# Setup path for the small weights (contiguous loads, repetition and PE transposes in place of strided DMAs) and the placement of the second x prefetch of each batch

A Trainium2 kernel in raw Bass, reviewed for correctness before it was run.

## The reference

~~~python
import numpy as np
import jax
import jax.numpy as jnp
def _softmax(x, axis=-1):
    return jax.nn.softmax(x, axis=axis)
def _gelu(x):
    return jax.nn.gelu(x, approximate=True)
def _silu(x):
    return jax.nn.silu(x)
def _sigmoid(x):
    return jax.nn.sigmoid(x)
def _layernorm(x, axis=-1, eps=1e-5):
    m = jnp.mean(x, axis=axis, keepdims=True)
    v = jnp.var(x, axis=axis, keepdims=True)
    return (x - m) / jnp.sqrt(v + eps)
def _scatter_add(tgt, idx, src, axis=0):
    return tgt.at[idx].add(src)
def _segment_sum(src, seg, n):
    return jax.ops.segment_sum(src, seg, n)
kernel_name = 'mk_conv_preact_d2_conv_nhwc1024_6090da'
def setup_inputs(seed: int = 0):
    np.random.seed(seed)
    _w = jnp.asarray
    def _rec_inputs():
        import jax
        import jax.numpy as jnp
        _gk = jax.random.key(seed)
        x = -0.0003929 + 0.9999 * jax.random.normal(jax.random.fold_in(_gk, 1), (4, 64, 64, 1024), jnp.float32)
        return x
    x = _rec_inputs()
    def _L0_conv_setup():
        import jax, jax.numpy as jnp
        import numpy as np
        import math
        NUM_HEADS = 8
        FDIM = 64
        NUM_BUCKETS = 32
        MAX_DISTANCE = 128
        def _relative_position_bucket(rel_pos, num_buckets=NUM_BUCKETS, max_distance=MAX_DISTANCE):
            nb = num_buckets // 2
            ret = (rel_pos >= 0).astype(jnp.int32) * nb
            n = jnp.abs(rel_pos)
            max_exact = nb // 2
            is_small = n < max_exact
            val_large = max_exact + (jnp.log(jnp.maximum(n, 1).astype(jnp.float32) / max_exact) / math.log(max_distance / max_exact) * (nb - max_exact)).astype(jnp.int32)
            val_large = jnp.minimum(val_large, nb - 1)
            return ret + jnp.where(is_small, n, val_large)
        key = jax.random.key(seed)
        k = jax.random.split(key, 5)
        B, Nin, F, T = (4, 64, FDIM, 1024)
        N = NUM_HEADS * FDIM
        x = jax.random.normal(k[0], (B, Nin, F, T), dtype=jnp.float32)
        w_in = jax.random.normal(k[1], (NUM_HEADS, Nin), dtype=jnp.float32) / np.sqrt(Nin)
        w_qk = jax.random.normal(k[2], (2 * N, N), dtype=jnp.float32) / np.sqrt(N)
        w_out = jax.random.normal(k[3], (Nin, NUM_HEADS), dtype=jnp.float32) / np.sqrt(NUM_HEADS)
        rel_bias = jax.random.normal(k[4], (NUM_BUCKETS, NUM_HEADS), dtype=jnp.float32) * 0.02
        return {'x': x, 'w_in': w_in, 'w_qk': w_qk, 'w_out': w_out, 'rel_bias': rel_bias}
    _L0_conv_all = _L0_conv_setup()
    _L0_conv_in = {k: v for k, v in _L0_conv_all.items() if k in ('w_in', 'w_qk', 'w_out', 'rel_bias', )}
    del _L0_conv_all
    def _L1_conv_setup():
        import jax, jax.numpy as jnp
        import numpy as np
        B, C, N, D = (64, 16, 8, 1024)
        key = jax.random.key(seed)
        k1, k2, k3 = jax.random.split(key, 3)
        coeffs = jax.random.normal(k1, (B, C, N, D), dtype=jnp.float32)
        bound = 1.0 / np.sqrt(D)
        W = jax.random.uniform(k2, (D, D), dtype=jnp.float32, minval=-bound, maxval=bound)
        b = jax.random.uniform(k3, (D,), dtype=jnp.float32, minval=-bound, maxval=bound)
        threshold = jnp.float32(0.1)
        return {'coeffs': coeffs, 'W': W, 'b': b, 'threshold': threshold}
    _L1_conv_all = _L1_conv_setup()
    _L1_conv_in = {k: v for k, v in _L1_conv_all.items() if k in ('W', 'b', 'threshold', )}
    del _L1_conv_all
    return {
        "x": x,
        "L0_conv_w_in": _L0_conv_in["w_in"],
        "L0_conv_w_qk": _L0_conv_in["w_qk"],
        "L0_conv_w_out": _L0_conv_in["w_out"],
        "L0_conv_rel_bias": _L0_conv_in["rel_bias"],
        "L1_conv_W": _L1_conv_in["W"],
        "L1_conv_b": _L1_conv_in["b"],
        "L1_conv_threshold": _L1_conv_in["threshold"],
    }
def reference(x, L0_conv_w_in, L0_conv_w_qk, L0_conv_w_out, L0_conv_rel_bias, L1_conv_W, L1_conv_b, L1_conv_threshold):
    import jax
    import jax.numpy as jnp
    def _L0_conv_ref(x, w_in, w_qk, w_out, rel_bias):
        import jax, jax.numpy as jnp
        import numpy as np
        import math
        NUM_HEADS = 8
        FDIM = 64
        NUM_BUCKETS = 32
        MAX_DISTANCE = 128
        def _relative_position_bucket(rel_pos, num_buckets=NUM_BUCKETS, max_distance=MAX_DISTANCE):
            nb = num_buckets // 2
            ret = (rel_pos >= 0).astype(jnp.int32) * nb
            n = jnp.abs(rel_pos)
            max_exact = nb // 2
            is_small = n < max_exact
            val_large = max_exact + (jnp.log(jnp.maximum(n, 1).astype(jnp.float32) / max_exact) / math.log(max_distance / max_exact) * (nb - max_exact)).astype(jnp.int32)
            val_large = jnp.minimum(val_large, nb - 1)
            return ret + jnp.where(is_small, n, val_large)
        B, Nin, F, T = x.shape
        h, f = (NUM_HEADS, FDIM)
        scale = f ** (-0.5)
        xi = jnp.einsum('bcft,hc->bhft', x, w_in)
        xr = xi.reshape(B, h * f, T)
        v = xr.reshape(B, h, f, T).transpose(0, 1, 3, 2)
        qk = jnp.einsum('bct,dc->bdt', xr, w_qk)
        qk = qk.reshape(B, h, 2 * f, T).transpose(0, 1, 3, 2)
        q, k = (qk[..., :f], qk[..., f:])
        sim = jnp.einsum('bhnd,bhmd->bhnm', q, k)
        q_pos = jnp.arange(T)
        k_pos = jnp.arange(T)
        rel = k_pos[None, :] - q_pos[:, None]
        buckets = _relative_position_bucket(rel)
        bias = rel_bias[buckets]
        bias = bias.transpose(2, 0, 1)[None]
        sim = (sim + bias) * scale
        attn = jax.nn.softmax(sim, axis=-1)
        out = jnp.einsum('bhnm,bhmd->bhnd', attn, v)
        out = out.transpose(0, 1, 3, 2)
        out = jnp.einsum('bhft,ch->bcft', out, w_out)
        return out
    def _L1_conv_ref(coeffs, W, b, threshold):
        import jax, jax.numpy as jnp
        import numpy as np
        B, C, N, D = (64, 16, 8, 1024)
        gate = jax.nn.sigmoid(jnp.einsum('bcnd,ed->bcne', coeffs, W) + b)
        gated = coeffs * gate
        return jnp.where(jnp.abs(gated) < threshold, jnp.float32(0.0), gated)
    def _gn(v, G=32, eps=1e-5):
        B_, H_, W_, C_ = v.shape
        g = v.reshape(B_, H_, W_, G, C_ // G)
        m = jnp.mean(g, axis=(1, 2, 4), keepdims=True)
        s = jnp.var(g, axis=(1, 2, 4), keepdims=True)
        return ((g - m) / jnp.sqrt(s + eps)).reshape(v.shape)
    def _ln_c(v, eps=1e-6):
        m = jnp.mean(v, axis=-1, keepdims=True)
        s = jnp.var(v, axis=-1, keepdims=True)
        return (v - m) / jnp.sqrt(s + eps)
    def _ln_t(v, eps=1e-5):
        m = jnp.mean(v, axis=-1, keepdims=True)
        s = jnp.var(v, axis=-1, keepdims=True)
        return (v - m) / jnp.sqrt(s + eps)
    def _to_tokens(v):
        B_, H_, W_, C_ = v.shape
        return v.reshape(B_, H_ * W_, C_)
    def _from_tokens(t, like):
        return t.reshape(like.shape)
    x = x + _L0_conv_ref(_gn(x), L0_conv_w_in, L0_conv_w_qk, L0_conv_w_out, L0_conv_rel_bias)
    x = x + _L1_conv_ref(_gn(x), L1_conv_W, L1_conv_b, L1_conv_threshold)
    return x
_drawn_inputs = setup_inputs
def setup_inputs(seed=0):
    import zlib
    import numpy as np
    out = dict(_drawn_inputs(seed))
    spreads = {}
    factors = {'L0_conv_rel_bias': 8.0, 'L1_conv_b': 8.0}
    for name, (base, spread) in spreads.items():
        noise = np.random.default_rng([zlib.crc32(name.encode()), seed]).standard_normal(out[name].shape)
        drawn = base * np.exp(spread * noise) if base else spread * noise
        out[name] = jnp.asarray(drawn.astype(out[name].dtype))
    for name, factor in factors.items():
        out[name] = (out[name] * factor).astype(out[name].dtype)
    return out
~~~

## The kernel before

This version passed the check below.

Parts that the change does not touch are left out, as marked.

~~~python
from contextlib import ExitStack
import numpy as np
import concourse.bass as bass
from concourse import mybir
F32 = mybir.dt.float32
F16 = mybir.dt.float16
ALU = mybir.AluOpType
ACT = mybir.ActivationFunctionType
AX = mybir.AxisListType
P = 128
NB, NC, NF, T = 4, 64, 64, 1024
NH = 8
TB = T // P
TOK = NC * NF
NT = TOK // P
GROUP = 32
BUCKETS = 32
CH = 512
NCH = TOK // CH
CB = NH * NF // P
EPS = 1e-5
SCALE = float(NF) ** -0.5
WQK_UP, W_UP = 64.0, 256.0
BAND = 3 * P
MROW, BROW, KROWS = 64, 96, 112
PVW = 2 * NF + 1
INW = P + 2 * NH
MUSES = 2 * TB + 1
POOL_J = (3, 6)
DVE_J = tuple(j for j in range(T // P) if j not in POOL_J)
ENGINES = 5
# ... lines 32 to 73 left out
def build(nc, x, w_in, w_qk, w_out, rel_bias, W, bvec, thr, C, out):
    ctx = ExitStack()
    with ctx:
        def sb(name, shape, dt):
            return ctx.enter_context(nc.sbuf_tensor(name, shape, dt))
        def sem(name):
            return ctx.enter_context(nc.semaphore(name))
        wqk_d = nc.dram_tensor("wqk_split", (NH, P, 2 * CB * P), F16, kind="Internal").ap()
        w_d = nc.dram_tensor("w_split", (P, 2 * TB * T), F16, kind="Internal").ap()
        dvec_d = nc.dram_tensor("bias_vectors", (NH, 2, 2, 512), F16, kind="Internal").ap()
        xT = sb("xT", [P, TB, TOK], F32)
        xrT = sb("xrT", [P, TB, NH * NF], F32)
        rev = sb("rev", [P, P], F16)
        gavg = sb("gavg", [P, P], F32)
        idin = sb("idin", [P, INW], F32)
        ident = idin[:, 0:P]
        kin = idin[:, P:INW].rearrange("p (h f) -> p h f", h=NH)
        kout = sb("kout", [P, TB, NC, 2], F32)
        basemask = sb("basemask", [P, T], F16)
        mxmask = sb("mxmask", [TB, TB, P], F16)
        sumw = sb("sumw", [P, NH], F32)
        bcol = sb("bcol", [P, TB], F32)
        thrc = sb("thrc", [P, 1], F32)
        basea = sb("basea", [P, NH], F32)
        basec = sb("basec", [P, NH], F32)
# ... lines 99 to 109 left out
        AREA = 17408
        area = sb("area", [P, AREA], F32)
        used = [0]
        def start_layout():
            used[0] = 0
        def view(words, dt=F32):
            a = area[:, used[0]:used[0] + words]
            used[0] += words
            assert used[0] <= AREA, used[0]
            return a.bitcast(F16) if dt == F16 else a
# ... lines 120 to 122 left out
        wT_lo = view(TB * T // 2, F16).rearrange("p (k e) -> p k e", k=TB)
        ld_w = [xT[:, n // 4, (n % 4) * T:(n % 4 + 1) * T] for n in range(2 * TB)]
        wqT_hi, wqT_lo = (xT[:, 4, q * CB * T // 2:(q + 1) * CB * T // 2].bitcast(F16).rearrange("p (k e) -> p k e", k=CB)
                          for q in range(2))
        used[0] = 0
        def small(words, dt=F32):
            a = xT[:, 5, used[0]:used[0] + words]
            used[0] += words
            assert used[0] <= TOK, used[0]
            return a.bitcast(F16) if dt == F16 else a
        bstage = small(2 * 2 * 512 // 2, F16).rearrange("p (s l k) -> p s l k", s=2, l=2)
        bucket_sb = small(1024)
        side_sb = small(2 * P)
        rb_sb = small(NH)
        ones = small(P)
        winrep = small(NH)
        woutrep = small(NC)
        parity = small(2)
        fmask = small(16)
        hilo = small(2)
        side_v = [small(NH) for _ in range(2)]
        side_h = [small(NH // 2, F16) for _ in range(2)]
        side_l = [small(NH) for _ in range(2)]
        side_x = [small(NH) for _ in range(2)]
        start_layout()
        xr_hi = view(CB * T // 2, F16).rearrange("p (k t) -> p k t", k=CB)
        xr_lo = view(CB * T // 2, F16).rearrange("p (k t) -> p k t", k=CB)
        QA = [view(T // 2, F16) for _ in range(2)]
        KA = [view(T // 2, F16) for _ in range(2)]
        QB = [view(T // 2, F16) for _ in range(2)]
        KB = [view(T // 2, F16) for _ in range(2)]
        wq = [view(2 * CB * P // 2, F16).rearrange("p (l k d) -> p l k d", l=2, k=CB) for _ in range(2)]
        V = [view(TB * (PVW + 1) // 2, F16).rearrange("p (k v) -> p k v", k=TB) for _ in range(2)]
        D = [view(2 * BAND // 2, F16).rearrange("p (l w) -> p l w", l=2) for _ in range(2)]
        DM = [view(BAND // 2, F16) for _ in range(2)]
# ... lines 158 to 166 left out
        GH, GL = [], []
# ... lines 168 to 170 left out
        WH = view(TB * T // 2, F16).rearrange("p (k e) -> p k e", k=TB)
        WL = view(TB * T // 2, F16).rearrange("p (k e) -> p k e", k=TB)
# ... lines 173 to 176 left out
        Y = [view(CH) for _ in range(2)]
        ps = ctx.enter_context(nc.psum_tensor("ps", [P, 8, CH], F32))
        def bank(k):
            return ps[:, k, :]
        def inblock(u, k):
            return ps[:, 3 * (u % 2) + k // 3, (k % 3) * INW:(k % 3 + 1) * INW]
        def inparts(u, a, z):
            two = ps[:, 3 * (u % 2):3 * (u % 2) + 2, 0:3 * INW].rearrange("p b (q v) -> p b q v", q=3)[:, :, :, a:z]
            one = ps[:, 3 * (u % 2) + 2, 0:2 * INW].rearrange("p (q v) -> p q v", q=2)[:, :, a:z]
            return two, one
        def otile(i, a, b):
            return ps[:, 5 + i // 3, (i % 3) * PVW + a:(i % 3) * PVW + b]
        phase = sem("phase")
        carrier = sem("wait_carrier")
        st_done, sum_done = sem("statistics_done"), sem("sums_done")
        ld = sem("ld")
        id_ld = sem("identity_loaded")
        w_st = sem("w_stored")
        ldw = [sem(f"ldw{s}") for s in range(6)]
        su_pe, su_act, su_dve, su_st = sem("su_pe"), sem("su_act"), sem("su_dve"), sem("su_st")
        chain = sem("chain")
        xl = [sem(f"x_loaded{s}") for s in range(2)]
        xt_done = sem("xT_written")
        tile_done = sem("tiles_projected")
        mom_rdy, gm_rdy, var_rdy, sq_rdy, gn_rdy = (sem(n) for n in ("moments", "group_means", "variance", "root", "norm_ready"))
        xn_rdy, xt_bank, xh_rdy, xlo_rdy = (sem(n) for n in ("xr_normalised", "xr_transposed", "xr_head", "xr_rest"))
        kc_ld = sem("krow_loaded")
        off_rdy = sem("offsets_ready")
        init_v = sem("ones_columns")
        wq_ld = [sem(f"wqk_loaded{s}") for s in range(2)]
        d_ld = [sem(f"band_loaded{s}") for s in range(2)]
        dm_ld = [sem(f"band_head_loaded{s}") for s in range(2)]
# ... lines 209 to 231 left out
        PH = 4
# ... lines 233 to 238 left out
        PROJ = {0: 0, 2: 1}
        SLOTS = {6 + k: k for k in range(MUSES - 1)}
        SLOTS[23] = MUSES - 1
        def mbank(h, u):
            return bank(3 + (par(h) + u) % 2)
        TURNS = [0, 1, 2, 3, 4, 5, 6, 7, None, 8, 9, 10, 11, 12, 13, 14, 15, None]
        def turn_bank(i):
            return bank(TURNS.index(i) % 3)
        def wait_turn(eng, prev, cur, b, i):
            q = TURNS.index(i) - 3
# ... lines 249 to 261 left out
        def band(j, half):
            a, z = max(P * (j - 1), CH * half), min(P * (j + 2), CH * (half + 1))
            return (a - CH * half, z - CH * half, a - P * (j - 1)) if a < z else None
        def hankel(src):
            return bass.AP(tensor=src.tensor, offset=src.offset, ap=[[1, P], *[list(d) for d in list(src.ap)[1:]]])
        block = ctx.enter_context(nc.Block())
        @block.sync
        def _(sp):
            def load_x(b, g2, s):
                sp.dma_start(xld[s], x.rearrange("b (p i) t -> b p i t", i=NT)[
                    bass.ds(b, 1), :, bass.ds(g2 * 8 + 4 * s, 4), :].rearrange("a p i t -> (a p) i t")).then_inc(xl[s], 16)
            sp.dma_start(ident[:, :], C["ident"]).then_inc(id_ld, 16)
            for q in range(2):
                sp.dma_start(xT[:, q, :].rearrange("p (n c) -> p n c", n=4)[:, :, 0:NH * NF],
                             w_qk[4 * q * P:4 * (q + 1) * P, :].rearrange("(n p) c -> p n c", n=4)).then_inc(ldw[q], 16)
            for q in range(4):
                sp.dma_start(xT[:, 2 + q // 2, (q % 2) * 2 * T:(q % 2 + 1) * 2 * T].rearrange("p (n c) -> p n c", n=2),
                             W[2 * q * P:2 * (q + 1) * P, :].rearrange("(n p) c -> p n c", n=2)).then_inc(ldw[2 + q], 16)
            load_x(0, 0, 0)
            load_x(0, 0, 1)
            sp.wait_ge(su_dve, 2 * TB)
            for h in range(NH):
                for l, part in enumerate((wqT_hi, wqT_lo)):
                    sp.dma_start(wqk_d[h, :, l * CB * P:(l + 1) * CB * P].rearrange("p (k d) -> p k d", k=CB),
                                 part[:, :, h * P:(h + 1) * P]).then_inc(su_st, 16)
            sp.wait_ge(su_dve, 4 * TB + 1)
            sp.dma_start(dvec_d.rearrange("h s l k -> h (s l k)"),
                         bstage[0:NH].rearrange("p s l k -> p (s l k)")).then_inc(su_st, 16)
            sp.wait_ge(su_st, 16 * (2 * NH + 1))
            for s in range(2):
                sp.sem_inc(stored[s], 16)
            end_phase_sp(sp, 1)
            for l, part in enumerate((wT_hi, wT_lo)):
                sp.dma_start(w_d[:, l * TB * T:(l + 1) * TB * T], part.rearrange("p k e -> p (k e)")).then_inc(w_st, 16)
            def batch(b, more):
                with sp.Fori(0, NCH // 2 - 1) as g2:
                    for s in range(2):
                        sp.wait_ge(tile_done, b * NT + g2 * 8 + 4 * s + 12)
                        load_x(b, g2 + 1, s)
                sp.wait_ge(w_st, 32)
                end_phase_sp(sp, b * PH + 2)
                for s in range(2):
                    sp.dma_start(KA[s][MROW:KROWS, :], C["krow"]).then_inc(kc_ld, 16)
                def load_head(h, waits):
                    n, s = num(b, h), par(h)
                    hd = h[0] * 2 + h[1]
                    if waits:
                        sp.wait_ge(pj_rdy, n * 2 - 2)
                    sp.dma_start(wq[s], wqk_d[bass.ds(hd, 1), :, :]
                                 .rearrange("a p (l k d) -> (a p) l k d", l=2, k=CB)).then_inc(wq_ld[s], 16)
                    if waits:
                        sp.wait_ge(m_rdy, n * MUSES - MUSES)
                    for side in range(2):
                        src = dvec_d[bass.ds(hd, 1), side, 0:1, side * 192:side * 192 + 192]
                        sp.dma_start(DM[s][:, side * 192:side * 192 + 192].unsqueeze(1), hankel(src)).then_inc(dm_ld[s], 16)
                    if waits:
                        sp.wait_ge(s_rdy, n * 2 * TB - 2 * TB)
                    for side in range(2):
                        src = dvec_d[bass.ds(hd, 1), side, :, side * 192:side * 192 + 192]
                        sp.dma_start(D[s][:, :, side * 192:side * 192 + 192],
                                     hankel(src)).then_inc(d_ld[s], 16)
                for c in range(2):
                    load_head((0, c), False)
                with sp.Fori(0, NH // 2 - 1) as hp:
                    for c in range(2):
                        load_head((hp, 2 + c), True)
# ... lines 328 to 331 left out
                ob = out.rearrange("b (p i) t -> b p i t", i=NT)
                def store(cc):
                    for e in range(TB):
                        sp.wait_ge(os_rdy, b * (NCH * TB) + cc * TB + e + 1)
                        sp.dma_start(ob[bass.ds(b, 1), :, bass.ds(cc * 4, 4), e * P:(e + 1) * P]
                                     .rearrange("a p i t -> (a p) i t"),
                                     ost[e % 2].rearrange("p (u e) -> p u e", u=4)).then_inc(stored[e % 2], 16)
                with sp.Fori(0, NCH - 1) as cc:
                    store(cc)
                if more:
                    sp.wait_ge(mm_rdy, b * (NCH * TB) + (NCH - 1) * TB)
                    load_x(b + 1, 0, 0)
                store(NCH - 1)
                for s in range(2):
                    sp.wait_ge(stored[s], b * (16 * NCH * TB // 2) + 16 * NCH * TB // 2 + 16)
                if more:
                    load_x(b + 1, 0, 1)
                end_phase_sp(sp, b * PH + 5)
            with sp.Fori(0, NB - 1) as b:
                batch(b, True)
            batch(NB - 1, False)
        @block.tensor
        def _(pe):
            pe.wait_ge(id_ld, 16)
            for n in range(2 * TB):
                if n % 4 == 0 or n >= TB and n % 2 == 0:
                    pe.wait_ge(ldw[n // 4 if n < TB else 2 + (n - TB) // 2], 16)
                if n >= 4:
                    pe.wait_ge(su_dve, 2 * (n - 4) + 2)
                for k in range(CB if n < TB else TB):
                    mm = pe.transpose(ps[:, 2 * (n % 4) + k // 4, (k % 4) * P:(k % 4 + 1) * P],
                                      ld_w[n][:, k * P:(k + 1) * P], ident[:, :])
                mm.then_inc(su_pe, 1)
            pe.wait_ge(su_dve, 4 * TB)
            pe.wait_ge(ld, 16 * (11 + 2 + NH + 2))
            for s in range(2):
                pe.matmul(bank(s)[0:NH, :], rb_sb[0:BUCKETS, :], bucket_sb[0:BUCKETS, s * 512:(s + 1) * 512],
                          start=True, stop=True)
                pe.matmul(bank(2 + s)[:, 0:NH], side_sb[0:BUCKETS, s * P:(s + 1) * P], rb_sb[0:BUCKETS, :],
                          start=True, stop=True)
            pe.matmul(bank(4)[:, 0:NH], ones, winrep, start=True, stop=True).then_inc(su_pe, 1)
            end_phase(pe, 1)
            with pe.Fori(0, NB) as b:
                with pe.Fori(0, NCH // 2) as g2:
                    for s in range(2):
                        pe.wait_ge(xl[s], b * (16 * NCH // 2) + g2 * 16 + 16)
                        for u in range(4):
                            n = b * NT + g2 * 8 + 4 * s + u
                            pe.wait_ge(xt_done, n + 1)
                            for k in range(TB):
# ... lines 382 to 385 left out
                pe.wait_ge(mom_rdy, b * 2 + 1)
                pe.matmul(bank(0)[:, 0:2 * TB], gavg[:, :], mom[:, :, :].rearrange("p a k -> p (a k)"),
                          start=True, stop=True).then_inc(gm_rdy, 1)
                for half in range(2):
                    pe.wait_ge(xn_rdy, b * TB + 4 * half + 4)
                    for k in range(CB):
                        for q in range(4):
                            mm = pe.transpose(bank(CB * half + k)[:, q * P:(q + 1) * P],
                                              xrT[:, 4 * half + q, k * P:(k + 1) * P], ident[:, :])
                        mm.then_inc(xt_bank, 1)
                def project(h, half):
# ... lines 397 to 406 left out
                def m_use(h, u):
                    n, s = num(b, h), par(h)
                    MB = mbank(h, u)
# ... lines 410 to 422 left out
                    else:
                        pe.wait_ge(mx_rdy, n + 1)
                        pe.transpose(MB[0:TB, 0:P], mx[:, :], ident[:, :]).then_inc(m_rdy, 1)
                def scores(prev, cur, nxt, j):
                    n, s = num(b, cur), par(cur)
# ... lines 428 to 489 left out
                for g in range(4):
                    for half in range(2):
                        for q in range(4):
                            mm = pe.transpose(bank(2 * g + half)[:, q * P:(q + 1) * P],
                                              xrT[:, 4 * half + q, g:NH * NF:4], ident[:, :])
                        mm.then_inc(ot_rdy, 1)
                pe.wait_ge(ob_act, b * 4 + 4)
                pe.wait_ge(ob_dve, b * 4 + 4)
                for cc in range(NCH):
                    for k in range(TB):
                        if cc >= 1:
                            pe.wait_ge(x1_done, b * (NCH * TB) + (cc - 1) * TB + k + 1)
                        pe.matmul(bank(k), osb[:, cc // 2, k * P:(k + 1) * P],
                                  kout[:, 4 * (cc % 2):4 * (cc % 2) + 4, :, :].rearrange("p i c f -> p (i c f)"),
                                  start=True, stop=True).then_inc(op_rdy, 1)
                pe.wait_ge(mom_rdy, b * 2 + 2)
                pe.matmul(bank(0)[:, 0:2 * TB], gavg[:, :], mom[:, :, :].rearrange("p a k -> p (a k)"),
                          start=True, stop=True).then_inc(gm_rdy, 1)
                end_phase(pe, b * PH + 4)
                def y_transpose(cc, e, first):
# ... lines 510 to 513 left out
                    for u in range(4):
                        mm = pe.transpose(bank(4 + e % 2)[:, u * P:(u + 1) * P], Y[e % 2][:, u * P:(u + 1) * P], ident[:, :])
                    mm.then_inc(yt_rdy, 1)
                def chunk(cc, s, first):
                    base = b * (NCH * TB) + cc * TB
                    for e in range(TB):
                        if not (first and e < 4):
                            pe.wait_ge(gate_rdy, base + e - 3)
                        for k in range(TB):
                            if e == 0:
                                pe.wait_ge(gl_rdy, base + k + 1)
                            for l, (wp, gp) in enumerate(((WH, GH), (WH, GL), (WL, GH))):
                                mm = pe.matmul(bank(e % 4), wp[:, k, e * P:(e + 1) * P], gp[s][:, k, :],
                                               start=(k == 0 and l == 0), stop=(k == TB - 1 and l == 2))
                        mm.then_inc(mm_rdy, 1)
                        if e >= 2:
                            y_transpose(cc, e - 2, first and e < 4)
                        elif not first:
                            y_transpose(cc - 1, e + 6, False)
                pe.wait_ge(w_ld, b * 32 + 32)
                chunk(0, 0, True)
                with pe.Fori(0, NCH // 2 - 1) as c2:
                    for c in range(2):
                        chunk(c2 * 2 + (c + 1), (c + 1) % 2, False)
                chunk(NCH - 1, 1, False)
                for e in (TB - 2, TB - 1):
                    y_transpose(NCH - 1, e, False)
                end_phase(pe, b * PH + 5)
        @block.scalar
        def _(act):
            for dst, src in ((rev[:, :], C["rev"]), (gavg[:, :], C["gavg"]),
                             (ones, C["ones"]), (parity, C["parity"]), (fmask, C["fmask"]),
                             (basemask[:, :], C["basemask"]), (mxmask[:, :, :].rearrange("p a b -> p (a b)"), C["mxmask"]),
                             (bucket_sb[0:BUCKETS, :], C["bucket"]), (side_sb[0:BUCKETS, :], C["side"]),
                             (hilo, C["hilo"]), (rb_sb[0:BUCKETS, :], rel_bias)):
                act.dma_start(dst, src).then_inc(ld, 16)
            with nc.allow_non_contiguous_dma(reason="a few thousand words of small weights"):
                w_in_t = w_in.rearrange("h c -> c h")
                w_out_t = w_out.rearrange("c h -> h c")
                for q in range(2):
                    act.dma_start(winrep[q:P:2, :], w_in_t).then_inc(ld, 16)
                for h in range(NH):
                    act.dma_start(woutrep[16 * h:16 * h + 16, :],
                                 w_out_t[h:h + 1, :].to_broadcast((16, NC))).then_inc(ld, 16)
                act.dma_start(bcol[:, :], bvec.rearrange("(k p) -> p k", p=P)).then_inc(ld, 16)
                act.dma_start(thrc[:, :], thr.rearrange("(a k) -> a k", a=1).to_broadcast((P, 1))).then_inc(ld, 16)
            for n in range(2 * TB):
                act.wait_ge(su_pe, n + 1)
                kk = CB if n < TB else TB
                src = ps[:, 2 * (n % 4):2 * (n % 4) + 2, :].rearrange("p a (k e) -> p (a k) e", k=4)[:, 0:kk, :]
                e0 = (n % TB) * P
                nc.scalar.activation((wqT_hi if n < TB else wT_hi)[:, :, e0:e0 + P], src, ACT.Copy,
                                     scale=WQK_UP if n < TB else W_UP).then_inc(su_act, 1)
            act.sem_inc(sum_done, 4)
            act.sem_inc(xt_done, 2)
            end_phase(act, 1)
            with act.Fori(0, NB) as b:
                with act.Fori(0, NCH // 2) as g2:
                    for u in range(8):
                        act.wait_ge(tile_done, b * NT + g2 * 8 + u + 9)
                        two, one = inparts(u, 0, P)
                        nc.scalar.activation(xT[:, 0:6, bass.ds((g2 * 8 + u) * P, P)].rearrange("p (b q) n -> p b q n", b=2),
                                             two, ACT.Copy)
                        nc.scalar.activation(xT[:, 6:8, bass.ds((g2 * 8 + u) * P, P)], one, ACT.Copy)
                        dst = xrT[:, :, :].rearrange("p k (a i) -> p k a i", i=NT)
                        dst = dst[:, :, :, bass.ds(g2 * 8 + u, 1)].rearrange("p k a i -> p k (a i)")
                        two, one = inparts(u, P, INW)
                        nc.scalar.activation(dst[:, 0:6, :].rearrange("p (b q) a -> p b q a", b=2), two, ACT.Copy)
                        nc.scalar.activation(dst[:, 6:8, :], one, ACT.Copy).then_inc(xt_done, 1)
                end_phase(act, b * PH + 2)
                act.wait_ge(var_rdy, b * 2 + 1)
                nc.scalar.activation(tiny[:, 1, :], tiny[:, 0, :], ACT.Sqrt).then_inc(sq_rdy, 1)
                for n in range(2 * CB):
                    act.wait_ge(xt_bank, b * 2 * CB + n + 1)
                    nc.scalar.activation(xr_hi[:, n % CB, (n // CB) * CH:(n // CB + 1) * CH], bank(n), ACT.Copy).then_inc(xh_rdy, 1)
                def qk_heads(h, half):
                    n, s = num(b, h), par(h)
                    src = mbank(h, half)
                    cols = slice(half * CH, (half + 1) * CH)
                    act.wait_ge(pj_rdy, n * 2 + half + 1)
                    nc.scalar.activation(QB[s][0:64, cols], src[0:64, :], ACT.Copy, scale=1.0 / WQK_UP)
                    nc.scalar.activation(KB[s][64:P, cols], src[64:P, :], ACT.Copy, scale=1.0 / WQK_UP).then_inc(qk_hi, 1)
                def o_rest(h):
                    act.wait_ge(pv_done, num(b, h) * TB + TB)
# ... lines 598 to 630 left out
                for g in range(4):
                    act.wait_ge(ot_rdy, b * 8 + 2 * g + 1)
                    nc.scalar.activation(osb[:, g, 0:CH], bank(2 * g), ACT.Copy).then_inc(ob_act, 1)
                act.wait_ge(op_rdy, b * (NCH * TB) + 1)
                with act.Fori(0, 4) as g:
# ... lines 636 to 647 left out
                def normalise(cc, k, free):
# ... lines 649 to 651 left out
                    nc.scalar.activation(g32[k % 2], xT[:, k, bass.ds(cc * CH, CH)], ACT.Identity,
                                         bias=nmr[:, k:k + 1], scale=rstd[:, k:k + 1]).then_inc(g_rdy, 1)
                def chunk(cc, first, more):
                    for e in range(TB):
                        n = b * (NCH * TB) + cc * TB + e
# ... lines 657 to 674 left out
        def _(pool):
            pool.sem_inc(o_done, 1)
            end_phase(pool, 1)
            with pool.Fori(0, NB) as b:
                end_phase(pool, b * PH + 2)
                def v_parts(h, first):
                    n, s = num(b, h), par(h)
                    src = xrT[:, :, bass.ds((h[0] * 2 + h[1]) * NF, NF)]
                    if not first:
                        pool.wait_ge(pv_done, n * TB - TB)
                    nc.gpsimd.tensor_copy(V[s][:, :, NF:2 * NF], src).then_inc(v_hi, 1)
                    pool.wait_ge(v_hi, n + 1)
                    alone(pool)
                    nc.gpsimd.tensor_tensor(V[s][:, :, 0:NF], src, V[s][:, :, NF:2 * NF], ALU.subtract).then_inc(v_rdy, 1)
                def scale_o(h):
                    n = num(b, h)
                    o = xrT[:, :, bass.ds((h[0] * 2 + h[1]) * NF, NF)]
                    pool.wait_ge(o_free, n + 1)
                    alone(pool)
                    nc.gpsimd.tensor_tensor(o, o, osum[:, :].unsqueeze(2).to_broadcast((P, TB, NF)), ALU.mult).then_inc(o_done, 1)
                def p_rest_pool(h, j):
                    n = num(b, h)
# ... lines 697 to 712 left out
                head(None, (0, 0), (0, 1), True)
                with pool.Fori(0, NH // 2 - 1) as hp:
                    for c in range(2):
                        head((hp, c), (hp, c + 1), (hp, c + 2), False)
# ... lines 717 to 720 left out
                def rest(cc, s, k):
                    m = b * (NCH * TB) + cc * TB + k
                    pool.wait_ge(gh_rdy, m + 1)
                    nc.gpsimd.tensor_tensor(GL[s][:, k, :], g32[k % 2], GH[s][:, k, :], ALU.subtract).then_inc(gl_rdy, 1)
                def chunk(cc, s, first, more):
                    for e in range(TB):
                        n = b * (NCH * TB) + cc * TB + e
                        if more:
                            rest(cc + 1, 1 - s, e)
                        pool.wait_ge(th_rdy, n + 1)
                        if not (first and e < 2):
                            pool.wait_ge(yt_rdy, n - 1)
                        nc.gpsimd.tensor_tensor(Y[e % 2], ubuf[e % 2], xT[:, e, bass.ds(cc * CH, CH)], ALU.add).then_inc(y_rdy, 1)
                for k in range(TB):
                    rest(0, 0, k)
                chunk(0, 0, True, True)
                with pool.Fori(0, NCH // 2 - 1) as c2:
                    for c in range(2):
                        chunk(c2 * 2 + (c + 1), (c + 1) % 2, False, True)
                chunk(NCH - 1, 1, False, False)
                end_phase(pool, b * PH + 5)
        @block.vector
        def _(dve):
            for n in range(2 * TB):
                dve.wait_ge(su_act, n + 1)
                kk = CB if n < TB else TB
                src = ps[:, 2 * (n % 4):2 * (n % 4) + 2, :].rearrange("p a (k e) -> p (a k) e", k=4)[:, 0:kk, :]
                e0 = (n % TB) * P
                nc.vector.scalar_tensor_tensor(out=(wqT_lo if n < TB else wT_lo)[:, :, e0:e0 + P], in0=src, scalar=WQK_UP if n < TB else W_UP,
                                               in1=(wqT_hi if n < TB else wT_hi)[:, :, e0:e0 + P], op0=ALU.mult, op1=ALU.subtract).then_inc(su_dve, 2)
            dve.wait_ge(ld, 16 * (11 + 2 + NH + 2))
            nc.vector.tensor_tensor(kin, winrep.unsqueeze(2).to_broadcast((P, NH, 2)),
                                    parity.unsqueeze(1).to_broadcast((P, NH, 2)), ALU.mult)
            for il in range(TB):
                nc.vector.tensor_tensor(kout[:, il, :, :], woutrep.unsqueeze(2).to_broadcast((P, NC, 2)),
                                        fmask[:, 2 * il:2 * il + 2].unsqueeze(1).to_broadcast((P, NC, 2)), ALU.mult)
            dve.wait_ge(su_pe, 2 * TB + 1)
            link = [0]
            def step(ins):
                link[0] += 1
                ins.then_inc(chain, 1)
                dve.wait_ge(chain, link[0])
            nc.vector.tensor_scalar(sumw[:, :], bank(4)[:, 0:NH], 0.5, None, ALU.mult)
            for s in range(2):
                nc.vector.tensor_copy(bstage[0:NH, s, 0, :], bank(s)[0:NH, :])
                nc.vector.tensor_copy(side_v[s], bank(2 + s)[:, 0:NH])
                step(nc.vector.tensor_copy(side_h[s], bank(2 + s)[:, 0:NH]))
                nc.vector.tensor_tensor(bstage[0:NH, s, 1, :], bank(s)[0:NH, :], bstage[0:NH, s, 0, :], ALU.subtract)
                step(nc.vector.tensor_tensor(side_l[s], side_v[s], side_h[s], ALU.subtract))
                step(nc.vector.tensor_scalar(side_x[s], side_l[s], hilo[:, 1:2], None, ALU.mult))
                step(nc.vector.scalar_tensor_tensor(out=side_l[s], in0=side_h[s], scalar=hilo[:, 0:1], in1=side_x[s],
                                                    op0=ALU.mult, op1=ALU.add))
            nc.vector.tensor_tensor(basea[:, :], side_l[0], side_l[1], ALU.subtract)
            nc.vector.tensor_copy(basec[:, :], side_l[1]).then_inc(su_dve, 1)
# ... lines 775 to 777 left out
            SETUP_STEPS = link[0]
            NORM_STEPS = 10
            with dve.Fori(0, NB) as b:
                def norm(which):
# ... lines 782 to 793 left out
                    if which:
                        dve.wait_ge(sum_done, b * (NCH * TB // 2) + NCH * TB // 2 + 4)
                        step(nc.vector.tensor_reduce(tiny[:, 4:6, 0:TB // 2], sums[:, :, :, :], AX.X, ALU.add))
                        nc.vector.tensor_scalar(mom[:, :, 1:TB:2], tiny[:, 4:6, 0:TB // 2], 1.0 / TOK, None, ALU.mult)
                    every = slice(0, TB, 1 + which)
                    nc.vector.tensor_copy(mom[:, 0, every], mv[:, every, 0])
                    step(nc.vector.tensor_tensor(tiny[:, 2, every], mv[:, every, 0], mv[:, every, 0], ALU.mult))
                    nc.vector.tensor_tensor(mom[:, 1, every], tiny[:, 2, every], mv[:, every, 1], ALU.add).then_inc(mom_rdy, 1)
                    dve.wait_ge(gm_rdy, b * 2 + which + 1)
                    step(nc.vector.tensor_copy(gm[:, :, :], bank(0)[:, 0:2 * TB].rearrange("p (a k) -> p a k", a=2)))
                    nc.vector.tensor_scalar(nmean[:, :], gm[:, 0, :], -1.0, None, ALU.mult)
                    step(nc.vector.tensor_tensor(tiny[:, 2, :], gm[:, 0, :], gm[:, 0, :], ALU.mult))
                    step(nc.vector.tensor_tensor(tiny[:, 3, :], gm[:, 1, :], tiny[:, 2, :], ALU.subtract))
                    nc.vector.tensor_scalar(tiny[:, 0, :], tiny[:, 3, :], 0.0, EPS, ALU.max, ALU.add).then_inc(var_rdy, 1)
# ... lines 808 to 824 left out
                nc.vector.tensor_tensor(off[:, :, :], nmr[:, :].unsqueeze(2).to_broadcast((P, TB, NH)),
                                        sumw[:, :].unsqueeze(1).to_broadcast((P, TB, NH)), ALU.mult).then_inc(off_rdy, 1)
                dve.wait_ge(off_rdy, b + 1)
                alone(dve)
                for k in range(TB):
                    row = xrT[:, k, :].rearrange("p (h f) -> p h f", h=NH)
                    nc.vector.scalar_tensor_tensor(out=row, in0=row, scalar=rstd[:, k:k + 1],
                                                   in1=off[:, k, :].unsqueeze(2).to_broadcast((P, NH, NF)),
                                                   op0=ALU.mult, op1=ALU.add).then_inc(xn_rdy, 1)
                for n in range(2 * CB):
                    dve.wait_ge(xh_rdy, b * 2 * CB + n + 1)
                    cols = slice((n // CB) * CH, (n // CB + 1) * CH)
                    nc.vector.tensor_tensor(xr_lo[:, n % CB, cols], bank(n), xr_hi[:, n % CB, cols], ALU.subtract).then_inc(xlo_rdy, 1)
                def qk_rests(h, half):
                    n, s = num(b, h), par(h)
# ... lines 840 to 852 left out
                def m_read(h, u):
                    n, s = num(b, h), par(h)
                    MB = mbank(h, u)
# ... lines 856 to 861 left out
                    else:
                        nc.vector.tensor_tensor(QA[s][MROW:MROW + TB, :].rearrange("p (a q) -> p a q", a=TB),
                                                MB[0:TB, 0:P].unsqueeze(1).to_broadcast((TB, TB, P)), mxmask[:, :, :],
                                                ALU.mult).then_inc(row_rdy, 1)
                        dve.wait_ge(row_rdy, n + 1)
                        dve.sem_inc(m_free, 1)
# ... lines 868 to 910 left out
                for g in range(4):
                    dve.wait_ge(ot_rdy, b * 8 + 2 * g + 2)
                    nc.vector.tensor_copy(osb[:, g, CH:T], bank(2 * g + 1)).then_inc(ob_dve, 1)
                with dve.Fori(0, 4) as g:
                    for half in range(2):
# ... lines 916 to 931 left out
                def stage(cc, e, n):
                    dve.wait_ge(yt_rdy, n + 1)
                    dve.wait_ge(stored[e % 2], b * (16 * NCH * TB // 2) + cc * (16 * TB // 2) + 16 * (e // 2) + 16)
                    nc.vector.tensor_copy(ost[e % 2], bank(4 + e % 2)).then_inc(os_rdy, 1)
                def chunk(cc, s, first, more):
                    base = b * (NCH * TB) + cc * TB
                    for e in range(TB):
# ... lines 939 to 945 left out
                        nc.vector.tensor_scalar(ubuf[e % 2], xT[:, e, bass.ds(cc * CH, CH)], rstd[:, e:e + 1], nmr[:, e:e + 1],
                                                ALU.mult, ALU.add).then_inc(u_rdy, 1)
                        dve.wait_ge(u_rdy, n + 1)
                        dve.wait_ge(gate_rdy, n + 1)
                        nc.vector.tensor_tensor(ubuf[e % 2], ubuf[e % 2], gate[e % 2], ALU.mult).then_inc(gd_rdy, 1)
                        dve.wait_ge(ab_rdy, n + 1)
                        nc.vector.scalar_tensor_tensor(out=ubuf[e % 2], in0=gate[e % 2], scalar=thrc[:, 0:1], in1=ubuf[e % 2],
                                                       op0=ALU.is_ge, op1=ALU.mult).then_inc(th_rdy, 1)
                        if e >= 2:
                            stage(cc, e - 2, n - 2)
# ... lines 956 to 967 left out
def kernel(**inputs):
# ... lines 969 to 972 left out
    def give(name, a):
        a = np.ascontiguousarray(a)
        arrays[name] = a
        return nc.dram_tensor(name, a.shape, mybir.dt.from_np(a.dtype), kind="ExternalInput").ap()
# ... lines 977 to 982 left out
    out = nc.dram_tensor("out", (NB, TOK, T), F32, kind="ExternalOutput").ap()
# ... lines 984 to 987 left out
~~~

## The change

The kernel used to build `winrep`, `woutrep` and `bcol` with element-strided and many small DMAs. This version loads `w_in`, `w_out` and `b` contiguously, repeats columns on the Vector engine, transposes the results on the Tensor engine into one PSUM bank and copies them out. `kin` and `kout` are then built at the start of setup, while the big weights are still loading. The load of the second x buffer moves to the head of each batch, so setup carries less DMA traffic and every batch has the same shape for this load.

~~~diff
--- before.py
+++ after.py
@@ -134,8 +134,10 @@
         bucket_sb = small(1024)
         side_sb = small(2 * P)
         rb_sb = small(NH)
         ones = small(P)
+        w_in_sb, w_out_sb, b_sb = small(NC), small(NH), small(P)
+        w_in_x, w_out_x = small(P), small(P)
         winrep = small(NH)
         woutrep = small(NC)
         parity = small(2)
         fmask = small(16)
@@ -189,9 +191,10 @@
         phase = sem("phase")
         carrier = sem("wait_carrier")
         st_done, sum_done = sem("statistics_done"), sem("sums_done")
         ld = sem("ld")
-        id_ld = sem("identity_loaded")
+        id_ld, small_ld = sem("identity_loaded"), sem("small_inputs_loaded")
+        rep_rdy, rep_pe, rep_done = sem("columns_repeated"), sem("small_inputs_transposed"), sem("small_inputs_copied")
         w_st = sem("w_stored")
         ldw = [sem(f"ldw{s}") for s in range(6)]
         su_pe, su_act, su_dve, su_st = sem("su_pe"), sem("su_act"), sem("su_dve"), sem("su_st")
         chain = sem("chain")
@@ -277,9 +280,8 @@
             for q in range(4):
                 sp.dma_start(xT[:, 2 + q // 2, (q % 2) * 2 * T:(q % 2 + 1) * 2 * T].rearrange("p (n c) -> p n c", n=2),
                              W[2 * q * P:2 * (q + 1) * P, :].rearrange("(n p) c -> p n c", n=2)).then_inc(ldw[2 + q], 16)
             load_x(0, 0, 0)
-            load_x(0, 0, 1)
             sp.wait_ge(su_dve, 2 * TB)
             for h in range(NH):
                 for l, part in enumerate((wqT_hi, wqT_lo)):
                     sp.dma_start(wqk_d[h, :, l * CB * P:(l + 1) * CB * P].rearrange("p (k d) -> p k d", k=CB),
@@ -293,8 +295,9 @@
             end_phase_sp(sp, 1)
             for l, part in enumerate((wT_hi, wT_lo)):
                 sp.dma_start(w_d[:, l * TB * T:(l + 1) * TB * T], part.rearrange("p k e -> p (k e)")).then_inc(w_st, 16)
             def batch(b, more):
+                load_x(b, 0, 1)
                 with sp.Fori(0, NCH // 2 - 1) as g2:
                     for s in range(2):
                         sp.wait_ge(tile_done, b * NT + g2 * 8 + 4 * s + 12)
                         load_x(b, g2 + 1, s)
@@ -343,28 +346,32 @@
                     load_x(b + 1, 0, 0)
                 store(NCH - 1)
                 for s in range(2):
                     sp.wait_ge(stored[s], b * (16 * NCH * TB // 2) + 16 * NCH * TB // 2 + 16)
-                if more:
-                    load_x(b + 1, 0, 1)
                 end_phase_sp(sp, b * PH + 5)
             with sp.Fori(0, NB - 1) as b:
                 batch(b, True)
             batch(NB - 1, False)
         @block.tensor
         def _(pe):
             pe.wait_ge(id_ld, 16)
+            pe.wait_ge(rep_rdy, 1)
+            pe.transpose(bank(7)[:, 0:NH], w_in_x[0:NH, :], ident[0:NH, 0:NH])
+            pe.transpose(bank(7)[:, NH:NH + NC], w_out_x[0:NC, :], ident[0:NC, 0:NC])
+            pe.transpose(bank(7)[:, NH + NC:NH + NC + TB], b_sb[0:TB, :], ident[0:TB, 0:TB]).then_inc(rep_pe, 1)
             for n in range(2 * TB):
                 if n % 4 == 0 or n >= TB and n % 2 == 0:
                     pe.wait_ge(ldw[n // 4 if n < TB else 2 + (n - TB) // 2], 16)
+                if n == 3:
+                    pe.wait_ge(rep_done, 1)
                 if n >= 4:
                     pe.wait_ge(su_dve, 2 * (n - 4) + 2)
                 for k in range(CB if n < TB else TB):
                     mm = pe.transpose(ps[:, 2 * (n % 4) + k // 4, (k % 4) * P:(k % 4 + 1) * P],
                                       ld_w[n][:, k * P:(k + 1) * P], ident[:, :])
                 mm.then_inc(su_pe, 1)
             pe.wait_ge(su_dve, 4 * TB)
-            pe.wait_ge(ld, 16 * (11 + 2 + NH + 2))
+            pe.wait_ge(ld, 16 * 10)
             for s in range(2):
                 pe.matmul(bank(s)[0:NH, :], rb_sb[0:BUCKETS, :], bucket_sb[0:BUCKETS, s * 512:(s + 1) * 512],
                           start=True, stop=True)
                 pe.matmul(bank(2 + s)[:, 0:NH], side_sb[0:BUCKETS, s * P:(s + 1) * P], rb_sb[0:BUCKETS, :],
@@ -540,24 +547,18 @@
                     y_transpose(NCH - 1, e, False)
                 end_phase(pe, b * PH + 5)
         @block.scalar
         def _(act):
-            for dst, src in ((rev[:, :], C["rev"]), (gavg[:, :], C["gavg"]),
-                             (ones, C["ones"]), (parity, C["parity"]), (fmask, C["fmask"]),
+            for dst, src in ((w_in_sb[0:NH, :], w_in), (w_out_sb[0:NC, :], w_out),
+                             (b_sb[0:TB, :], bvec.rearrange("(k p) -> k p", p=P)),
+                             (parity, C["parity"]), (fmask, C["fmask"])):
+                act.dma_start(dst, src).then_inc(small_ld, 16)
+            for dst, src in ((rev[:, :], C["rev"]), (gavg[:, :], C["gavg"]), (ones, C["ones"]),
                              (basemask[:, :], C["basemask"]), (mxmask[:, :, :].rearrange("p a b -> p (a b)"), C["mxmask"]),
                              (bucket_sb[0:BUCKETS, :], C["bucket"]), (side_sb[0:BUCKETS, :], C["side"]),
-                             (hilo, C["hilo"]), (rb_sb[0:BUCKETS, :], rel_bias)):
+                             (hilo, C["hilo"]), (rb_sb[0:BUCKETS, :], rel_bias),
+                             (thrc[:, :], thr.rearrange("(a k) -> a k", a=1).to_broadcast((P, 1)))):
                 act.dma_start(dst, src).then_inc(ld, 16)
-            with nc.allow_non_contiguous_dma(reason="a few thousand words of small weights"):
-                w_in_t = w_in.rearrange("h c -> c h")
-                w_out_t = w_out.rearrange("c h -> h c")
-                for q in range(2):
-                    act.dma_start(winrep[q:P:2, :], w_in_t).then_inc(ld, 16)
-                for h in range(NH):
-                    act.dma_start(woutrep[16 * h:16 * h + 16, :],
-                                 w_out_t[h:h + 1, :].to_broadcast((16, NC))).then_inc(ld, 16)
-                act.dma_start(bcol[:, :], bvec.rearrange("(k p) -> p k", p=P)).then_inc(ld, 16)
-                act.dma_start(thrc[:, :], thr.rearrange("(a k) -> a k", a=1).to_broadcast((P, 1))).then_inc(ld, 16)
             for n in range(2 * TB):
                 act.wait_ge(su_pe, n + 1)
                 kk = CB if n < TB else TB
                 src = ps[:, 2 * (n % 4):2 * (n % 4) + 2, :].rearrange("p a (k e) -> p (a k) e", k=4)[:, 0:kk, :]
@@ -740,21 +741,31 @@
                 chunk(NCH - 1, 1, False, False)
                 end_phase(pool, b * PH + 5)
         @block.vector
         def _(dve):
+            dve.wait_ge(small_ld, 16 * 5)
+            nc.vector.tensor_copy(w_in_x[0:NH, :].rearrange("p (c r) -> p c r", c=NC),
+                                  w_in_sb[0:NH, :].unsqueeze(2).to_broadcast((NH, NC, 2)))
+            nc.vector.tensor_copy(w_out_x[0:NC, :].rearrange("p (h r) -> p h r", h=NH),
+                                  w_out_sb[0:NC, :].unsqueeze(2).to_broadcast((NC, NH, 16))).then_inc(rep_rdy, 1)
+            dve.wait_ge(rep_pe, 1)
+            nc.vector.tensor_copy(winrep, bank(7)[:, 0:NH])
+            nc.vector.tensor_copy(woutrep, bank(7)[:, NH:NH + NC])
+            nc.vector.tensor_copy(bcol[:, :], bank(7)[:, NH + NC:NH + NC + TB]).then_inc(rep_done, 1)
+            dve.wait_ge(rep_done, 1)
+            nc.vector.tensor_tensor(kin, winrep.unsqueeze(2).to_broadcast((P, NH, 2)),
+                                    parity.unsqueeze(1).to_broadcast((P, NH, 2)), ALU.mult)
+            for il in range(TB):
+                nc.vector.tensor_tensor(kout[:, il, :, :], woutrep.unsqueeze(2).to_broadcast((P, NC, 2)),
+                                        fmask[:, 2 * il:2 * il + 2].unsqueeze(1).to_broadcast((P, NC, 2)), ALU.mult)
             for n in range(2 * TB):
                 dve.wait_ge(su_act, n + 1)
                 kk = CB if n < TB else TB
                 src = ps[:, 2 * (n % 4):2 * (n % 4) + 2, :].rearrange("p a (k e) -> p (a k) e", k=4)[:, 0:kk, :]
                 e0 = (n % TB) * P
                 nc.vector.scalar_tensor_tensor(out=(wqT_lo if n < TB else wT_lo)[:, :, e0:e0 + P], in0=src, scalar=WQK_UP if n < TB else W_UP,
                                                in1=(wqT_hi if n < TB else wT_hi)[:, :, e0:e0 + P], op0=ALU.mult, op1=ALU.subtract).then_inc(su_dve, 2)
-            dve.wait_ge(ld, 16 * (11 + 2 + NH + 2))
-            nc.vector.tensor_tensor(kin, winrep.unsqueeze(2).to_broadcast((P, NH, 2)),
-                                    parity.unsqueeze(1).to_broadcast((P, NH, 2)), ALU.mult)
-            for il in range(TB):
-                nc.vector.tensor_tensor(kout[:, il, :, :], woutrep.unsqueeze(2).to_broadcast((P, NC, 2)),
-                                        fmask[:, 2 * il:2 * il + 2].unsqueeze(1).to_broadcast((P, NC, 2)), ALU.mult)
+            dve.wait_ge(ld, 16 * 10)
             dve.wait_ge(su_pe, 2 * TB + 1)
             link = [0]
             def step(ins):
                 link[0] += 1
~~~

## The check

The check is the build for the chip, then a run in the instruction-level simulator with its race detector on. The run must end, and the outputs must be finite and agree with the reference within bounds. The ways it can end:

A. it passes
B. a data race: two accesses to the same memory (SBUF, PSUM or DRAM) that nothing orders, a PSUM bank conflict among them
C. a semaphore race: a wait that different increments can meet, or an increment or clear that is not ordered with a wait and can change what the wait sees
D. deadlock or hang: instructions wait on each other for ever, whether the build finds the cycle, the simulator stops, or the run times out
E. NaN or inf turns up in an output or on the way
F. wrong values: finite, but they differ from the reference by more than the check allows
G. a read of memory that was never written or still holds another tile's data, or an access out of bounds
H. the build refuses the kernel: no space, an operand or instruction that the hardware rules do not allow, or a check of the builder such as low-precision accumulation
I. the chip stops the program with an error

## The review, before the run

**Layout of the transposed weights.** `w_in_x[h, 2c+r] = w_in[h, c]`, so its transpose gives `winrep[2c+r, h]`. That equals the old `winrep[q:P:2, :]`. `w_out_x[c, 16h+r] = w_out[c, h]` gives `woutrep[16h+r, c]`, equal to the old 16-row blocks. `b_sb[k, p]` transposes to `bcol[p, k]`. The identities `[8,8]`, `[64,64]` and `[8,8]` match the contraction sizes. Outputs occupy columns 0:8, 8:72 and 72:80 of bank 7, and the three copies read the same ranges.

**Uninitialised reads.** The two repeats write 64·2 and 8·16 = 128 columns on 8 and 64 partitions, exactly what PE reads. `b_sb[0:8]` is fully loaded.

**Ordering of the new chain.**
- Five DMAs increment `small_ld`, and DVE waits for `16 * 5`. This covers `parity` and `fmask` as well.
- PE waits on `rep_rdy`, raised by the second DVE copy. The first copy finishes earlier on the same engine, and `b_sb` is ordered through DVE's wait.
- DVE reads bank 7 after `rep_pe`, which is on the last transpose.
- DVE waits on its own `rep_done` before `kin` and `kout` read `winrep` and `woutrep`. The same-engine read-after-write is therefore closed.
- There is no cycle: DVE needs only DMAs for `rep_rdy`, and PE needs only `id_ld` and `rep_rdy` for `rep_pe`.

**PSUM bank 7.** For n = 0, 1, 2 PE writes banks 0, 2 and 4. At n = 3 it waits for `rep_done`. With `CB` = 4 blocks that trip uses only bank 6, and bank 7 is first reused at n = 11. ACT's slice `[:, 0:kk, :]` also stays in the even bank while n < 8. Three starting transposes in one bank clear bits but not data, as the Trainium skill's PSUM page states. The existing loop already packs four transposes per bank the same way.

**`winrep` on PE.** The `ones, winrep` matmul used to rely on `ld`. Now `rep_done`, waited at n = 3, orders `winrep`, and `ld` orders `ones`. `bcol` and `kout` are used after the phase barrier.

**`ld` count.** The list is rev, gavg, ones, basemask, mxmask, bucket, side, hilo, rel_bias and thr, which is 10. Both waits became `16 * 10`.

**Scratch space.** `small` totals about 3,044 of 4,096 words, with 456 new. It lies in `xT[:, 5]`, apart from `ld_w` (rows 0 to 3) and `wqT` (row 4). ACT overwrites it only after phase 1.

**`kin` beside `ident`.** DVE now writes `idin[:, 128:144]` while PE reads `idin[:, 0:128]`. The bytes are disjoint on every partition.

**Moved x load.**
- `xl[1]` gets 1 + 3 = 4 loads per batch, or 64. That matches `b * (16 * NCH // 2) + g2 * 16 + 16`.
- `xl[0]` is unchanged: one early load plus three in the loop.
- In batch 0 the load follows `end_phase_sp(sp, 1)`. The old code loaded the buffer while the split weights were being built, so it does not overlap `wT_hi` or `wT_lo`, which are still being stored.
- Later batches issue it after `end_phase_sp(sp, b * PH + 5)`, later than before and after both `stored` waits. No new hazard with phase scratch or `ost` appears.
- The last batch also runs its own load, because the call now sits in `batch`. PE cannot starve: SP reaches the load right after the barrier and needs nothing from PE first.

**Numerics.** Only fp32 copies and fp32 transposes are added.

**Least trusted place.** The `thr` load moved out of `allow_non_contiguous_dma`. Its source is `[[0,128],[1,1]]` and its destination is `[P,1]`, so the innermost step is 1 on both sides. A last-dimension contiguity check should accept it. A check that drops size-1 dims first could refuse it. The other loads left outside the context are contiguous.

Chances: A 87%, B 3%, C 1%, D 2%, E 1%, F 1%, G 1%, H 3%, I 1%.

Forecast: A

## The result

The version passed the check.

## Which parts matter

Each of these was run through the same check:

- the change without its part at lines 366 to 559 (from `pe.wait_ge(ld, 16 * (11 + 2 + NH + 2))`) of the kernel before: deadlocked ("DeadlockException: Deadlock detected! / simulate(): machine quiescent with 64 timeline(s) still parked — deadlock: /   core 0 I-4034: parked on SemWait { wait: SyncWait { sync_type: semaphore, id: 117, ant_name: Some("su_pe"), wait_mode: sem_ge_imm, wait_value: Some(1), wait_reg: None }, receive_overhead_ns: 8 }")
- the change without its part at lines 744 to 756 (from `for n in range(2 * TB):`) of the kernel before: deadlocked ("DeadlockException: Deadlock detected! / simulate(): machine quiescent with 52 timeline(s) still parked — deadlock: /   core 0 I-4026: parked on SemWait { wait: SyncWait { sync_type: semaphore, id: 117, ant_name: Some("su_pe"), wait_mode: sem_ge_imm, wait_value: Some(1), wait_reg: None }, receive_overhead_ns: 8 }")

## Why

The run ended, showed no race, and its values agreed with the reference. The two runs with a part left out show that the rest of the change stops without ACT's new loads or without DVE's new part. Neither shows by itself that the handshake is enough.

**The handshake.** In code order, DVE opens with `dve.wait_ge(small_ld, 16 * 5)` and raises `rep_rdy` on its second copy. PE passes `pe.wait_ge(id_ld, 16)`, then `pe.wait_ge(rep_rdy, 1)`, and only afterwards enters the loop that increments `su_pe`. ACT issues its loads and then waits for `su_pe` at `n + 1`, which is 1 on trip n = 0.

With the part from the `ld` wait left out, ACT has its old list, and nothing increments `small_ld`. DVE stays at its first wait, `rep_rdy` is never raised, and PE never reaches its first `su_pe` increment.

With the DVE part left out, `rep_rdy` has no increment at all, and PE stops at the same place. DVE's first wait is then the old loop's `dve.wait_ge(su_act, n + 1)`, which ACT cannot satisfy.

Both reports print a wait on `su_pe` for 1, which matches ACT's trip n = 0. The PE and DVE positions are read from the code, since the printed text shows only one parked wait.

In the whole change the chain is DMAs, `rep_rdy`, `rep_pe`, `rep_done`. No link needs a later one, so there is no cycle.

**Counts.** Five DMAs give 80 on `small_ld`, and ten give 160 on `ld`. The old total was 23 DMAs. Keeping the old threshold of 368 beside the new list would have left its waiters parked for ever (not run).

**Bank 7.** The transposes fill columns 0:8, 8:72 and 72:80, and DVE reads them after `rep_pe`. The PE loop uses bank 6 alone at n = 3, because `CB` is 4, and first writes bank 7 at n = 11.

The order is held twice. `if n == 3` waits on `rep_done`. From n = 4, `pe.wait_ge(su_dve, 2 * (n - 4) + 2)` needs a DVE loop trip that comes after the bank 7 copies in DVE's program. The same holds for `winrep`, since PE waits for `su_dve` at `4 * TB` before the `ones, winrep` matmul. By the code, the wait at n = 3 is therefore a second guard (removing it: not run).

**The read after write on DVE.** `kin` and `kout` read `winrep` and `woutrep`, which DVE has just written. `dve.wait_ge(rep_done, 1)` closes this. The Trainium skill's page on VectorE reports stale reads when consecutive operations have no such wait, and that one operation in between also removed them; here the `bcol` copy lies in between as well. Leaving it out here was not run.

**Layout.** The inner repeat of 2 reproduces rows `2c+r`, and the inner repeat of 16 reproduces rows `16h+r`, as the old strided loads did. Repeating in the outer dimension would have permuted the rows and given wrong values (not run).

**The moved x load.** `xl[1]` receives one load at the head of `batch` and three in the loop, 64 per batch. PE waits for `b * 64 + 16` up to `b * 64 + 64`. Keeping the old tail load as well would have added 16 in each batch but the last and let PE's waits pass early (not run). SP issues the new load before any wait in the batch, so no wait inside the batch can hold it back.

**Not settled.** The definition of `xld` and the phase helpers are in omitted lines. That the moved load meets no other user of that memory rests on the clean run. The x move, the scratch additions and each single wait were not run separately.

## On a chip

The pass says nothing about how much setup time the contiguous loads save; no timing is shown. The stale same-engine read that the skill's VectorE page measured on trn2 is covered in the code by `dve.wait_ge(rep_done, 1)`, but no chip run is shown.

## The review in hindsight

The forecast was right. The deciding step was tracing the new chain engine by engine: DVE needs only DMAs for `rep_rdy`, and PE needs only `id_ld` and `rep_rdy` for `rep_pe`. Recounting both load lists, five on `small_ld` and ten on `ld`, closed the thresholds. The two deadlocks confirm that PE's start depends on ACT's new loads and on DVE's new part.

The place it trusted least, the `thr` load outside `allow_non_contiguous_dma`, was accepted by the build.

One detail can be added about the wait at n = 3. The review credits `rep_done` there with protecting bank 7 and with ordering `winrep`, which is right. The existing `su_dve` waits also order both, because DVE's loop follows the bank 7 copies in program order.

## What to carry to other kernels

When loads move from one semaphore to another, recount every increment and every threshold on both, and change issuer and waiter together: leaving out either the part with ACT's new loads or DVE's part of this change deadlocked the setup. When a new producer and consumer pair is put in front of an existing loop, list each engine's first waits in code order and check that no link needs a later one. On VectorE, give a result read by a following operation of the same engine a semaphore wait.
